# A change to a kernel

A Trainium2 kernel in raw Bass for eight cores. Each change is traced through the code before it is run; then its result is given, and at the end why.

## The inputs

From the reference program:

~~~python
kernel_name = 'mk_recurrent_d2_jaxref_r8_a1a90c'
~~~

The reference program's inputs, by name, type and shape, before any split over the cores:

~~~text
L0_attn_x: float32 [4, 1024, 128]
L0_attn_g1: float32 [128]
L0_attn_b1: float32 [128]
L0_attn_Wqkv_a: float32 [128, 384]
L0_attn_bqkv_a: float32 [384]
L0_attn_Wp_a: float32 [128, 128]
L0_attn_bp_a: float32 [128]
L0_attn_Wqkv_s: float32 [128, 384]
L0_attn_bqkv_s: float32 [384]
L0_attn_Wo_s: float32 [128, 128]
L0_attn_bo_s: float32 [128]
L0_attn_Wo: float32 [128, 128]
L0_attn_bo: float32 [128]
L0_attn_gm: float32 [128]
L0_attn_bm: float32 [128]
L0_attn_W1: float32 [128, 512]
L0_attn_b1m: float32 [512]
L0_attn_W2: float32 [512, 128]
L0_attn_b2m: float32 [128]
L0_ffn_W_fc: float32 [512, 128]
L0_ffn_ln_w: float32 [512]
L0_ffn_ln_b: float32 [512]
L0_ffn_W_proj: float32 [128, 512]
L1_attn_wq: float32 [1024, 128]
L1_attn_wk: float32 [1024, 128]
L1_attn_wv: float32 [1024, 128]
L1_attn_wo: float32 [128, 1024]
L1_ffn_w_gate: float32 [352, 128]
L1_ffn_w_up: float32 [352, 128]
L1_ffn_w_down: float32 [128, 352]
~~~

## The kernel

This version passes the check below. Parts that the changes do not touch are left out, as marked.

~~~python
from contextlib import ExitStack
import numpy as np
import concourse.bass as bass
from concourse import mybir
F32 = mybir.dt.float32
F32R = mybir.dt.float32r
BF16 = mybir.dt.bfloat16
I32 = mybir.dt.int32
ALU = mybir.AluOpType
ACT = mybir.ActivationFunctionType
X = mybir.AxisListType.X
NB, L, C = 1, 1024, 128
NCORES, NSEQ = 8, 4
P = 128
T = L // P
# ... lines 16 to 22 left out
WIN_SCALE = float(np.float32(1) / np.sqrt(np.float32(E0)))
L1_SCALE = float(E1) ** -0.5
NEG = -1e30
LN_EPS = 1e-5
C_ID, C_KLE, C_JGT, C_BLK, C_CAUS, C_SELA, C_SELB, C_HM, C_HMS, C_H4, C_PICK = (
    0, 128, 256, 384, 512, 768, 896, 1024, 1032, 1040, 1044)
C_N = 1046
W_QKVA, W_QKVS, W_PA, W_OS, W_O, W_1, W_2, W_FC, W_PROJ = 0, 384, 768, 896, 1024, 1152, 1664, 2176, 2688
W_N = 3200
V_G1, V_B1, V_BQA, V_BKA, V_BQS, V_BKS, V_BPA, V_BOS, V_GM, V_BM, V_B1M, V_LNW, V_LNB = (
    0, 1, 2, 3, 4, 5, 6, 7, 8, 9, 10, 14, 18)
V_N = 22
R_BV, R_BO, R_B2 = 0, 256, 384
R_N = 512
JOBS = (
    [("xaT", "a", 0), ("ka", "v", 1), ("qa", "v", 2), ("ks", "a", 3)]
    + [(f"KT{t}", "av"[t % 2], t) for t in range(4)]
    + [("qs", "a", 0)]
    + [(f"QT{t}", "av"[t % 2], (t + 1) % 4) for t in range(4)]
    + [("xnT", "v", 1), ("v0", "v", 3), ("v1", "v", 2),
     ("sumT0", "a", "b4"), ("mixed0", "v", "b0"), ("sumT1", "a", "b5")]
    + [("fT_00", "a", "b1"), ("fT_10", "a", "b2"), ("mixed1", "v", "b3"), ("fT_20", "v", "b6"), ("fT_30", "v", "b7")]
    + [(f"fT_{f}1", "aavv"[f], ("b1", "b2", "b6", "b7")[f]) for f in range(FB)]
    + [("ffn0", "a", "b4"), ("hT0", "v", "b0"), ("ffn1", "a", "b5"), ("hT1", "v", "b3")]
    + [(f"w1_{f}0", "a", ("b1", "b2", "b6", "b7")[f]) for f in range(FB)]
    + [(f"w1_{f}1", "a", ("b4", "b5", "b1", "b2")[f]) for f in range(FB)]
    + [("mlp0", "v", "b0"), ("mlp1", "v", "b3"), ("x1T0", "a", "b0"), ("x1T1", "a", "b3")]
)
JOB = {name: k for k, (name, _, _) in enumerate(JOBS)}
def drained_count(k):
    return sum(1 for _, e, _ in JOBS[:k + 1] if e == JOBS[k][1])
def banks_of(k):
    where = JOBS[k][2]
    return (int(where[1]),) if isinstance(where, str) else (2 * where, 2 * where + 1)
def before_on_banks(k):
    last = {max((i for i in range(k) if n in banks_of(i)), default=None) for n in banks_of(k)}
    return sorted(last - {None})
class Signal:
    def __init__(self, sem, per_seq, before=0):
        self.sem, self.per_seq, self.before = sem, per_seq, before
    def __call__(self, b, count):
        return self.sem, b * self.per_seq + (self.before + count)
TQ = T // 2
SLOTS = (3, 2, 1, 0)
WIDTH = [2 * P * (j + 1) for j in range(TQ)]
P_AT = [sum(WIDTH[:j]) for j in range(TQ)]
GROUPS = (((4, 2), (5, 2)), ((6, 3), (2, 1)), ((7, 3), (3, 1)), ((0, 0),), ((1, 0),))
NG = len(GROUPS)
NPT = 3
# ... lines 72 to 78 stand in the diff
def v_tiles_of(i):
    return range(V_AHEAD + 2 * (i - 1), V_AHEAD + 2 * i) if 1 <= i <= (V_ALL - V_AHEAD) // 2 else range(0)
def ring_order():
    uses = [("k", 0, 0), ("k", 0, 1), ("q", 0)]
    for i in range(NPAIR + 2):
        p, r, more = i - 1, i - 2, i + 1 < NPAIR
        pair = 0 <= p < NPAIR
        uses += [("rd", r), ("t", r, 3, 0)] if r >= 0 else []
        uses += [("t", p, 0, 0)] if pair else []
        uses += [("k", i + 1, 1)] if more else []
        uses += [("out", 1)] if r == NPAIR - 1 else []
        uses += [("t", p, 1, 0), ("t", p, 1, 1)] if pair else []
        uses += [("v", m) for m in range(4)] if i == 0 else []
        uses += [("out", 0)] if r == NPAIR // 2 - 1 else []
        uses += [("t", p, 2, 0), ("t", p, 2, 1)] if pair else []
        uses += [("q", i + 1), ("k", i + 1, 0)] if more else []
        uses += [("t", p, 0, 1)] if pair else []
        uses += [("v", m) for m in range(4, V_AHEAD)] if i == 0 else []
        uses += [("t", p, 4, 1), ("t", p, 4, 0), ("t", p, 3, 1)] if pair else []
        uses += [("v", m) for m in v_tiles_of(i)]
        uses += [("x", name) for name in X_AT.get(i, ())]
    return uses
VPAD = 24 + 32 * H0
RING = ring_order()
RING_AT = {use: at for at, use in enumerate(RING)}
RING_BANKS = (4, 5, 7)
T_ORDER = ((0, 1, 2, 4, 3), (1, 2, 0, 4, 3))
HALF = TQ // 2 * FI
WN = 2 * 3 * P + FI
FP4_STEPS = 18
FP4_BEFORE = 4
def program(nc, x, head_w, wv_t, wo_t, wtab, vtab, rtab, ctab, w_gate, w_up, w_down, out):
    with ExitStack() as ctx:
        def sb(name, shape, dt=F32):
            return ctx.enter_context(nc.sbuf_tensor(name, shape, dt))
        def sem(name):
            return ctx.enter_context(nc.semaphore(name))
        def sig(name, per_seq, before=0):
            return Signal(sem(name), per_seq, before)
        cst = sb("cst", [P, C_N])
        vec = sb("vec", [P, V_N])
        row = sb("row", [P, R_N])
        ident = cst[:, C_ID:C_ID + P]
        hmask = cst[:, C_HM:C_HM + HH]
        hmask_s = cst[:, C_HMS:C_HMS + HH]
        gmask = cst[:, C_H4:C_H4 + GH]
        ident_b = sb("ident_b", [P, P], BF16)
        causal_b = sb("causal_b", [P, 2 * P], BF16)
        sel = [cst[:, C_SELA:C_SELA + P], cst[:, C_SELB:C_SELB + P]]
# ... lines 128 to 140 left out
        xn = sb("xn", [P, T, C])
        xa = sb("xa", [P, T, C])
        tmp = sb("tmp", [P, T, C])
# ... lines 144 to 149 left out
        x1 = sb("x1", [P, T, C])
# ... lines 151 to 153 left out
        wnat = xn[:, 0:2 * 3, :].rearrange("p (k t) c -> p k t c", k=2)
        wdn_rest = sb("wdn_rest", [P, FI - 2 * P])
        wstage = ((xn[:, :, :].rearrange("p t c -> p (t c)"), slice(0, T * C)), (wdn_rest[:, :], slice(T * C, WN)))
# ... lines 157 to 177 left out
        rd_wide = tmp[:, TQ:T, :].rearrange("p t (h e) -> p t h e", h=2)
        qsc = sb("qsc", [P, 2, 4 * (WN // QB)])
        sg = x1[:, :, :].rearrange("p t c -> p (t c)")[:, 0:2 * FI].rearrange("p (k n) -> p k n", k=2)
        qfm = [w[:, k * GH:(k + 1) * GH, :] for k in range(2) for w in (x1, s0, gate)]
# ... lines 182 to 207 left out
        if True:
            def sb1(name, shape, dt=F32):
                return ctx.enter_context(nc.sbuf_tensor(name, shape, dt))
            kT_hi, kT_lo = ([sb1(f"kT_{part}{k}", [P, L], F32R) for k in range(2)] for part in ("hi", "lo"))
            qT_hi, qT_lo = ([sb1(f"qT_{part}{k}", [P, TQ * P], F32R) for k in range(2)] for part in ("hi", "lo"))
# ... lines 213 to 215 left out
            fa, fs, fy, fz0, fz1 = (sb1(f"fp4_{k}", [P, WN]) for k in "asyzw")
# ... lines 217 to 229 left out
        rdT, xqT = (hw_flat[:, k * 512:(k + 1) * 512] for k in range(2, 4))
        xnq = xa[:, TQ:T, :]
        xdq = xa[:, 0:TQ, :]
        x1q = s0[:, 0:TQ, :]
# ... lines 234 to 342 left out
        xnq_ready = sem("xnq_ready")
        x1q_ready = sem("x1q_ready")
# ... lines 345 to 392 left out
        def _(sp):
# ... lines 394 to 408 left out
            sp.dma_start(xn[:, 6:8, :].rearrange("p t c -> p (t c)"), w_down[:, 0:2 * P]).then_inc(wstage_in, 16)
# ... lines 410 to 414 left out
        def _(pool):
# ... lines 416 to 424 left out
            def rstd(b, k, dst, src):
                pool.wait_ge(*stat_in(b, k + 1))
                pool.tensor_tensor(dst, src, mhalf[:, :], ALU.pow).then_inc(rstd_out.sem, 1)
# ... lines 428 to 434 left out
            pool.tensor_scalar(wq, wq, WIN_SCALE, 0.0, ALU.mult, ALU.add).then_inc(wq_scaled, 1)
# ... lines 436 to 444 left out
            for b in range(NB):
                pool.wait_ge(row_in, 16)
                drained(pool, b, "xaT")
                pool.tensor_tensor(xa[:, :, :], xn[:, :, :], row[:, R_BO:R_BO + C].unsqueeze(1)
                                   .broadcast_to([P, T, C]), ALU.add).then_inc(xb_ready.sem, 1)
# ... lines 450 to 476 left out
                def state_sum(n):
                    if n == 1:
                        pool.wait_ge(*kv_out(b, 2))
                        pool.tensor_copy(state[:, 1, :], tmp[:, 0, :]).then_inc(state_step.sem, 1)
                    else:
                        pool.wait_ge(*state_step(b, n - 1))
                        pool.tensor_tensor(state[:, n, :], state[:, n - 1, :], tmp[:, n - 1, :], ALU.add)\
                            .then_inc(state_step.sem, 1)
                def lin_values(n):
                    if n < 5:
                        pool.wait_ge(*win_pv(b, T - 1 if n < 2 else T))
                    else:
                        pool.wait_ge(*lin_pv(b, n - 4))
                    pool.tensor_copy(pad_heads(lin_pad[n % 5]), val[:, n, C:2 * C].rearrange("p (h e) -> p h e", e=E0))\
                        .then_inc(lin_padded.sem, 1)
                def lin_mask(n):
                    pool.wait_ge(*lin_raw(b, n + 1))
                    to = am[(4 * n + 3) % 8]
                    pool.tensor_tensor(to, to, cst[:, C_KLE:C_KLE + P].unsqueeze(1).broadcast_to([P, GH, P]), ALU.mult)\
                        .then_inc(lin_own.sem, 1)
                pad_values(0)
                for n in range(T):
                    for u in range(4 * n, 4 * n + 3):
                        win_mask(u)
                    if n + 1 < T:
                        pad_values(n + 1)
                    win_mask(4 * n + 3)
                    if n == 4:
                        pool.wait_ge(*scan_out(b, 4))
                        pool.tensor_tensor(z2[:, :], z0[:, :], qf[:, :], ALU.mult).then_inc(den_in.sem, 1)
                    elif n == 6:
                        pool.wait_ge(*den_rec(b, 1))
                        pool.tensor_copy(lin_rd, z1[:, P:2 * P].rearrange("p (t h) -> p t h", h=H0).unsqueeze(3)
                                         .broadcast_to([P, T, H0, E0])).then_inc(den_wide.sem, 1)
                    if n in (1, 2, 3, 5, 6, 7):
                        mask_queries(n - 1 - (n > 4))
                for n in range(5):
                    lin_values(n)
                state_sum(1)
                for n in range(T):
                    lin_mask(n)
                    if n + 2 < T:
                        state_sum(n + 2)
                    if n < 2:
                        mask_queries(n + 6)
                    if 5 <= n + 4 < T:
                        lin_values(n + 4)
                    if n == 5:
                        rstd(b, 2, hst[:, 4, :], hst[:, 3, :])
                for a in range(2):
                    rstd_half(3 + a, a)
                pick = [cst[:, C_PICK + k:C_PICK + k + 1] for k in range(2)]
                fown = [0]
                def flink(ins):
                    fown[0] += 1
                    ins.then_inc(f_own, 1)
                    pool.wait_ge(f_own, fown[0])
                def own_blocks(dst, src):
                    flink(pool.tensor_scalar(tmp[:, 0:TQ, :], src[:, 0::2, :], pick[0], None, ALU.mult))
                    flink(pool.tensor_scalar(tmp[:, TQ:T, :], src[:, 1::2, :], pick[1], None, ALU.mult))
                    return pool.tensor_tensor(dst, tmp[:, 0:TQ, :], tmp[:, TQ:T, :], ALU.add)
                fp4_chain = (5.0, "double", 3.5, "add", 2.5, "add", "double", "sum",
                             0.75, "step", 1.25, "step", 1.75, "step")
                def fp4_step(part, n):
                    size = (WN, TQ * C, HALF, HALF)[part]
                    nb = WN // QB
                    fa_, fs_, fy_ = fa[:, 0:size], fs[:, 0:size], fy[:, 0:size]
                    b3 = lambda ap: ap.rearrange("p (n q) -> p n q", q=QB)
                    scale = lambda k: qsc[:, k, part * nb:part * nb + size // QB].unsqueeze(2)\
                        .broadcast_to([P, size // QB, QB])
                    if n == 0:
                        pool.wait_ge(fp4_abs, 2 * (part + 1))
                        pool.wait_ge(fp4_scale, part + 1)
                        flink(pool.tensor_tensor(b3(fa_), b3(fa_), scale(1), ALU.mult))
                    elif n == 1:
                        flink(pool.tensor_tensor(b3(fs_), b3(fs_), scale(0), ALU.mult))
                    elif n == 2:
                        flink(pool.tensor_scalar(fy_, fa_, 0.25, None, ALU.is_gt))
                    elif n < FP4_STEPS - 1:
                        op = fp4_chain[n - 3]
                        if op == "double":
                            flink(pool.tensor_tensor(fz0[:, 0:size], fz0[:, 0:size], fz0[:, 0:size], ALU.add))
                        elif op == "add":
                            flink(pool.tensor_tensor(fz0[:, 0:size], fz0[:, 0:size], fz1[:, 0:size], ALU.add))
                        elif op == "sum":
                            flink(pool.tensor_tensor(fy_, fy_, fz0[:, 0:size], ALU.add))
                        elif op == "step":
                            flink(pool.tensor_tensor(fy_, fy_, fz1[:, 0:size], ALU.add))
                        else:
                            flink(pool.tensor_scalar((fz0 if n == 3 else fz1)[:, 0:size], fa_, op, None, ALU.is_gt))
                    else:
                        dst = wdq if part == 0 else (
                            xdq if part == 1 else hh[:, (part - 2) * 2:(part - 1) * 2, :]).rearrange("p t n -> p (t n)")
                        pool.tensor_tensor(dst, fy_, fs_, ALU.mult).then_inc(fp4_done, 1)
                for n in range(FP4_STEPS):
                    if n == FP4_BEFORE:
# ... lines 573 to 583 stand in the diff
        def _(act):
            act.dma_start(vec[:, :], vtab).then_inc(vec_in, 16)
            act.dma_start(cst[:, :], ctab).then_inc(cst_in, 16)
            act.dma_start(wts[:, 0:W_PA], wtab[:, 0:W_PA]).then_inc(qkv_in, 16)
            act.dma_start(row[:, :], rtab.partition_broadcast(P)).then_inc(row_in, 16)
            act.wait_ge(cst_in, 16)
            act.wait_ge(vec_in, 16)
            for dst, src, n in ((ident_b, C_ID, P), (causal_b, C_CAUS, 2 * P)):
                act.activation(dst[:, :], cst[:, src:src + n], ACT.Copy).then_inc(set_a, 1)
            act.wait_ge(wts_in, 16)
            id4 = ident.rearrange("p (g t e) -> p t g e", t=4, e=E0)
            act.wait_ge(zero_reps, 1)
            for k, reps_of in enumerate(((0, 1), (2, 3), (0, 2), (1, 3))):
                to = pick_rep[:, k, :, :].rearrange("p t (g r e) -> p t g r e", r=4, e=E0)
                for rep in reps_of:
                    act.activation(to[:, :, :, rep, :], id4, ACT.Copy).then_inc(reps, 1)
            for k, w in enumerate((W_FC, W_PROJ)):
                act.activation(gate[:, 4 * k:4 * k + 4, :].rearrange("p t c -> p (t c)"), wts[:, w:w + FF], ACT.Abs,
                               accum_out=rsum[:, k:k + 1]).then_inc(abs_sums, 1)
            act.wait_ge(set_v, 5)
            for b in range(NB):
                def full(name):
                    act.wait_ge(*filled(b, JOB[name] + 1))
                full("xaT")
                act.activation(xaT[:, :], jflat("xaT"), ACT.Identity, bias=vec[:, V_B1:V_B1 + 1],
                               scale=vec[:, V_G1:V_G1 + 1]).then_inc(by_a.sem, 1)
                def features(job, neg_part, pos_part, bias, minus_bias, scale):
                    full(job)
                    act.activation(neg_part[:, :], jflat(job), ACT.Relu, bias=minus_bias, scale=-scale)\
                       .then_inc(feat_neg.sem, 1)
                    act.activation(pos_part[:, :], jflat(job), ACT.Relu, bias=bias, scale=scale).then_inc(by_a.sem, 1)
                    act.wait_ge(*feat_neg(b, 1 if job == "ks" else 2))
                    act.activation(neg_part[:, :], neg_part[:, :], ACT.Exp, scale=-1.0).then_inc(feat_exp.sem, 1)
                def split_hi_part(name, hi, bias):
                    full(name)
                    act.activation(hi[:, :], jflat(name), ACT.Identity, bias=bias).then_inc(split_hi.sem, 1)
                def copy_rep(name, dst):
                    full(name)
                    act.activation(dst[:, :], jflat(name), ACT.Copy).then_inc(by_a.sem, 1)
                split_hi_part("ka", ka_hi, vec[:, V_BKA:V_BKA + 1])
                split_hi_part("qa", qa_hi, bqa_s[:, 0:1])
                features("ks", z2, z3, vec[:, V_BKS:V_BKS + 1], bks_neg[:, 0:1], 1.0)
                copy_rep("KT0", KT[0])
                copy_rep("KT2", KT[2])
                features("qs", z0, z1, bqs_s[:, 0:1], bqs_neg[:, 0:1], WIN_SCALE)
                copy_rep("QT0", QT[0])
                copy_rep("QT2", QT[2])
                def win_whole(u):
                    act.wait_ge(*win_tr(b, u + 1))
# ... lines 633 to 709 left out
                def ln_squares(k, src):
                    act.wait_ge(*ln_mean(b, k + 1))
                    for t in range(4 * (k % 2), 4 * (k % 2) + 4):
                        ins = act.activation(tmp[:, t, :], src[:, t, :], ACT.Square, bias=st[:, 1, t:t + 1],
# ... lines 714 to 723 left out
                for dst, func in ((fa, ACT.Abs), (fs, ACT.Sign)):
                    for src, at in wstage:
                        ins = act.activation(dst[:, at], src, func)
# ... lines 727 to 745 left out
                ln_squares(2, x1)
                weights_part(0)
                weights_part(1)
                ln_squares(3, x1)
# ... lines 750 to 754 left out
                act.activation(xqT, bank(6), ACT.Copy).then_inc(xq_ready, 1)
# ... lines 756 to 779 left out
                    if p:
                        act.wait_ge(o_ready, p)
                    act.activation(rdT, ring_bank("rd", p), ACT.Copy).then_inc(rT_ready, 1)
                def fp4_parts(part):
                    act.wait_ge(fp4_done, part)
                    if part == 1:
                        src, size = xnq.rearrange("p t n -> p (t n)"), TQ * C
                        act.wait_ge(xnq_ready, 1)
                    else:
                        src, size = hh[:, (part - 2) * 2:(part - 1) * 2, :].rearrange("p t n -> p (t n)"), HALF
                        act.wait_ge(x_by_v, 2 * (part - 1))
                    act.activation(fa[:, 0:size], src, ACT.Abs).then_inc(fp4_abs, 1)
                    act.activation(fs[:, 0:size], src, ACT.Sign).then_inc(fp4_abs, 1)
                def ffn_part(name):
                    if name[0] == "u":
                        return
                    src = ring_bank("x", name)
                    act.wait_ge(x_full, X_JOBS.index(name) + 1)
                    if name == "xqT":
                        act.activation(xaT[:, 0:TQ * P], src, ACT.Copy).then_inc(x_by_a, 1)
                    elif name[0] == "w":
                        k = int(name[1])
                        n = min(P, FI - k * P)
                        for a in range(2):
                            act.activation(wgT[:, a, k * P:k * P + n], src[:, a * P:a * P + n], ACT.Copy)
                        act.activation(wdT[0:n, k, :], src[0:n, 2 * P:3 * P], ACT.Copy).then_inc(x_by_a, 1)
                    elif name == "down":
                        act.activation(gate[:, 0:TQ, :], src.rearrange("p (t c) -> p t c", t=TQ), ACT.Silu).then_inc(x_by_a, 1)
                    elif name[0] == "g":
                        if name == "g0":
                            act.wait_ge(x1q_ready, 1)
                        act.activation(sg[:, int(name[1]) % 2, :], src[:, 0:FI], ACT.Silu).then_inc(x_by_a, 1)
                    else:
                        k = int(name[3])
                        n = min(P, FI - k * P)
                        act.activation(hqT[k][0:n, :], src[0:n, :], ACT.Copy).then_inc(x_by_a, 1)
                k_hi_part(0, 0)
                k_hi_part(0, 1)
                q_hi_part(0)
                for i in range(NPAIR + 2):
                    p, r, now, more = i - 1, i - 2, i < NPAIR, i + 1 < NPAIR
                    behind = 0 <= p < NPAIR
                    if r >= 0:
                        rdenT_part(r)
                        pt_part(r, 3)
                    if behind:
                        pt_part(p, 0)
                    if more:
                        k_hi_part(i + 1, 1)
# ... lines 829 to 834 stand in the diff
                        v_part(0)
                        v_part(2)
                    if behind:
                        pt_part(p, 2)
                    if now:
                        exp(i, 1, 0)
                        exp(i, 1, 1)
                    if more:
                        q_hi_part(i + 1)
                        k_hi_part(i + 1, 0)
                    if now:
                        exp(i, 2, 0)
                        exp(i, 2, 1)
                        exp(i, 3, 0)
                        exp(i, 3, 1)
                    if i == 0:
                        v_part(4)
                        v_part(6)
                    if behind:
                        pt_part(p, 4)
# ... lines 855 to 865 stand in the diff
        @block.vector
        def _(dve):
            own = [0]
            def bc(ap, n):
                return ap.unsqueeze(2).broadcast_to([P, ap.shape[1], n])
            def bcm(ap, n):
                return ap.unsqueeze(1).broadcast_to([P, n, ap.shape[1]])
            def slink(ins):
                own[0] += 1
                ins.then_inc(v_own, 1)
                dve.wait_ge(v_own, own[0])
            def center_step(link, src, step):
                if step == 0:
                    link(dve.tensor_reduce(st[:, 0, :], src, X, ALU.add))
                    link(dve.tensor_scalar(st[:, 1, :], st[:, 0, :], -1.0 / C, None, ALU.mult))
                if step == 1:
                    link(dve.tensor_tensor(xc[:, :, :], src, bc(st[:, 1, :], C), ALU.add))
                if step == 2:
                    link(dve.tensor_tensor(tmp[:, :, :], xc[:, :, :], xc[:, :, :], ALU.mult))
                if step == 3:
                    link(dve.tensor_reduce(st[:, 6, :], tmp[:, :, :], X, ALU.add))
                if step == 4:
                    dve.tensor_scalar(st[:, 2, :], st[:, 6, :], 1.0 / C, LN_EPS, ALU.mult, ALU.add)\
                       .then_inc(stat_in.sem, 1)
            def center(link, b, k, src):
                for step in range(5):
                    center_step(link, src, step)
                dve.wait_ge(*rstd_out(b, k + 1))
            def fp4_scales(link, part, *srcs):
                at = part * (WN // QB)
                first = at
                for src in srcs:
                    n = src.shape[1] * src.shape[2] // QB
                    link(dve.tensor_reduce(qsc[:, 0, at:at + n], src.rearrange("p t (n q) -> p (t n) q", q=QB), X,
                                           ALU.max, apply_absolute_value=True))
                    at += n
                sc, rs = qsc[:, 0, first:at], qsc[:, 1, first:at]
                link(dve.tensor_scalar(sc, sc, 1.0 / 6.0, 1e-12, ALU.mult, ALU.max))
                link(dve.reciprocal(rs, sc))
                dve.tensor_scalar(sc, sc, 0.5, None, ALU.mult).then_inc(fp4_scale, 1)
            def scale_xn(link, b):
                dve.wait_ge(*rstd_out(b, 1))
                dve.tensor_tensor(xn[:, :, :], xc[:, :, :], bc(st[:, 3, :], C), ALU.mult).then_inc(xn_ready.sem, 1)
                link(dve.tensor_tensor(st[:, 1, :], st[:, 3, :], st[:, 3, :], ALU.mult))
                link(dve.scalar_tensor_tensor(st[:, 7, :], st[:, 6, :], 1.0 / C, st[:, 1, :], ALU.mult, ALU.mult))
                dve.tensor_scalar(st[:, 4, :], st[:, 7, :], LN_EPS, None, ALU.add).then_inc(stat_in.sem, 1)
            def scale_xa(b):
                dve.wait_ge(*rstd_out(b, 2))
                dve.wait_ge(*xn_ready(b, 1))
                dve.tensor_tensor(xa[:, :, :], xn[:, :, :], bc(st[:, 5, :], C), ALU.mult).then_inc(xn_ready.sem, 1)
# ... lines 916 to 925 left out
            dve.tensor_tensor(bsum[:, :], vec[:, V_BPA:V_BPA + 1], vec[:, V_BOS:V_BOS + 1], ALU.add).then_inc(set_v, 1)
            dve.wait_ge(set_pe, 1)
            slink(dve.tensor_scalar(half[:, 0:2], bank(7)[:, 0:2], 1.0 / (FF * C), 1e-6, ALU.mult, ALU.add))
# ... lines 929 to 932 left out
            for b in range(NB):
                own[0] = 0
                def link(ins):
# ... lines 936 to 940 left out
                def split_lo_part(k, name, lo, hi, bias):
                    dve.wait_ge(*split_hi(b, k))
                    dve.scalar_tensor_tensor(lo[:, :], jflat(name), bias, hi[:, :], ALU.add, ALU.subtract)\
                       .then_inc(by_v.sem, 1)
                def copy_rep(name, dst):
                    full(name)
                    dve.tensor_copy(dst[:, :], jflat(name)).then_inc(by_v.sem, 1)
                def feature(k, pos_part, ee, ff):
                    dve.wait_ge(*feat_exp(b, k))
                    dve.scalar_tensor_tensor(ff[:, :], ee[:, :], 0.0001, pos_part[:, :], ALU.add, ALU.add)\
# ... lines 951 to 962 left out
                for k in range(2):
                    full(f"v{k}")
                    dve.tensor_tensor(val[:, 4 * k:4 * k + 4, :],
                                      jflat(f"v{k}").rearrange("p (t n) -> p t n", n=2 * C),
                                      bcm(row[:, R_BV:R_BV + 2 * C], 4), ALU.add).then_inc(by_v.sem, 1)
# ... lines 968 to 980 left out
                def win_norm(n):
                    dve.wait_ge(*win_pv(b, n + 1))
                    link(dve.reciprocal(rden_w[:, :], bank(7)[:, P:2 * P]))
                    dve.tensor_tensor(winT[:, n * P:(n + 1) * P], bank(7)[:, 0:P], rden_w[:, :], ALU.mult)\
                       .then_inc(win_out.sem, 1)
                def kv_evac(k):
                    dve.wait_ge(*kv_full(b, k + 1))
                    m = 4 - k
                    dve.tensor_tensor(tmp[:, 4 * k:4 * k + m, :], bank(6)[:, 0:m * P].rearrange("p (t c) -> p t c", t=m),
# ... lines 990 to 1005 left out
                for n in range(T + 1):
# ... lines 1007 to 1013 left out
                    if n < 4:
# ... lines 1015 to 1017 left out
                        dve.tensor_tensor_scan(z0[:, at], kf[:, at], kf[:, at], z0[:, at.start - 1:at.start] if n else 0.0,
                                               ALU.add, ALU.bypass).then_inc(scan_out.sem, 1)
                    if n in (3, 4):
                        kv_evac(n - 3)
                    if n == 5:
                        dve.wait_ge(*den_full(b, 1))
                        dve.tensor_scalar(z1[:, 0:P], bank(6)[:, 0:P], 1e-6, None, ALU.add).then_inc(den_out.sem, 1)
# ... lines 1025 to 1032 left out
                for n in range(T + 1):
# ... lines 1034 to 1038 left out
                    if n == 2:
                        dve.wait_ge(wstage_in, 16 * 6)
                        fp4_scales(link, 0, xn[:, :, :], wdn_rest[:, :].unsqueeze(1))
# ... lines 1042 to 1046 left out
                    if n == 5:
                        dve.wait_ge(*hid_sq(b, 1))
                        dve.tensor_scalar(hst[:, 3, :], hst[:, 2, :], 1.0 / FF, LN_EPS, ALU.mult, ALU.add)\
# ... lines 1050 to 1055 left out
                def ln_mean_part(src, a):
                    at = half_of(a)
                    link(dve.tensor_reduce(st[:, 0, at], src[:, at, :], X, ALU.add))
                    dve.tensor_scalar(st[:, 1, at], st[:, 0, at], -1.0 / C, None, ALU.mult).then_inc(ln_mean.sem, 1)
                def ln_var_part(k, a):
                    at = half_of(a)
                    dve.wait_ge(*ln_sq(b, k + 1))
                    dve.tensor_scalar(st[:, 2, at], st[:, 6, at], 1.0 / C, LN_EPS, ALU.mult, ALU.add)\
                       .then_inc(stat_in.sem, 1)
                def ln_norm_part(k, dst, src, a):
                    dve.wait_ge(*rstd_out(b, 4 + k))
                    for t in range(4 * a, 4 * a + 4):
                        ins = dve.tensor_scalar(dst[:, t, :], src[:, t, :], st[:, 1, t:t + 1], st[:, 3, t:t + 1],
                                                ALU.add, ALU.mult)
                    ins.then_inc(xn_ready.sem, 1)
                def mixed_part(a):
                    at = half_of(a)
                    full(f"mixed{a}")
                    dve.tensor_tensor(s0[:, at, :], jtiles(f"mixed{a}"), xa[:, at, :], ALU.add).then_inc(by_v.sem, 1)
                    drained(dve, b, f"mixed{a}")
                    ln_mean_part(s0, a)
                def gated_part(a):
                    at = half_of(a)
                    drained(dve, b, f"ffn{a}")
                    link(dve.tensor_tensor(tmp[:, at, :], s0[:, at, :], gate[:, at, :], ALU.mult))
                    link(dve.tensor_tensor(s0[:, at, :], tmp[:, at, :], xs[:, at, :], ALU.add))
                def mlp_part(a):
                    at = half_of(a)
                    full(f"mlp{a}")
                    dve.tensor_tensor(tmp[:, at, :], jtiles(f"mlp{a}"), gate[:, at, :], ALU.mult).then_inc(by_v.sem, 1)
                    drained(dve, b, f"mlp{a}")
                    link(dve.tensor_tensor(x1[:, at, :], tmp[:, at, :], s0[:, at, :], ALU.add))
                    ln_mean_part(x1, a)
                for t in range(4, T):
                    dve.tensor_scalar(hid[:, t, :], hid[:, t, :], hst[:, 1, t:t + 1], hst[:, 4, t:t + 1],
                                      ALU.add, ALU.mult).then_inc(hid_norm_v.sem, 1)
                dve.wait_ge(*xb_ready(b, 1))
                def scaled_part(name, dst, scale, bias):
                    full(name)
                    dve.tensor_scalar(dst, jflat(name), vec[:, scale:scale + 1], vec[:, bias:bias + 1], ALU.mult, ALU.add)\
                       .then_inc(by_v.sem, 1)
                def feature_part(f, a):
                    scaled_part(f"fT_{f}{a}", hidT[:, f, a * 512:(a + 1) * 512], V_LNW + f, V_LNB + f)
                def normed_part(a):
                    scaled_part(f"hT{a}", xaT[:, a * 512:(a + 1) * 512], V_GM, V_BM)
                mixed_part(0)
                mixed_part(1)
                feature_part(2, 0)
                ln_var_part(0, 0)
                feature_part(3, 0)
                ln_norm_part(0, xa, s0, 0)
                feature_part(2, 1)
                ln_var_part(1, 1)
                feature_part(3, 1)
                normed_part(0)
                ln_norm_part(1, xa, s0, 1)
                normed_part(1)
                dve.wait_ge(*xn_ready(b, 4))
                link(dve.tensor_tensor(s0[:, :, :], s0[:, :, :], bcm(row[:, R_B2:R_B2 + C], T), ALU.add))
                gated_part(0)
                gated_part(1)
                dve.wait_ge(fp4_abs, 2)
                mlp_part(0)
                ln_var_part(2, 0)
                mlp_part(1)
                ln_norm_part(2, xn, x1, 0)
                ln_var_part(3, 1)
                ln_norm_part(3, xn, x1, 1)
                def k_lo_part(i, a):
                    dve.wait_ge(k_hi, k_count(i, a))
                    at = slice(a * 512, (a + 1) * 512)
                    dve.tensor_tensor(kT_lo[i % 2][:, at], ring_bank("k", i, a), kT_hi[i % 2][:, at], ALU.subtract)\
                       .then_inc(k_lo, 1)
                def q_lo_part(i):
                    dve.wait_ge(q_hi, i + 1)
                    dve.scalar_tensor_tensor(qT_lo[i % 2][:, :], ring_bank("q", i), L1_SCALE, qT_hi[i % 2][:, :],
                                             ALU.mult, ALU.subtract).then_inc(q_lo, 1)
                def row_max(i, n, h):
                    j = SLOTS[n]
                    dve.wait_ge(s_full, (i * TQ + n) * 2 + h + 1)
                    dve.tensor_reduce(nm1[:, i % 2, h, j:j + 1], scores_of(j, h), X, ALU.max, negate=True).then_inc(s_max, 1)
                def row_rden(p):
                    dve.wait_ge(s_exp, (p + 1) * 2 * TQ)
                    if p == 0:
                        dve.wait_ge(x1q_ready, 1)
                    link(dve.reciprocal(rd1[:, :, :], dn1[:, p % 2, :, :]))
                    dve.tensor_copy(rd_wide, rd1[:, :, :].rearrange("p h j -> p j h").unsqueeze(3)
                                    .broadcast_to([P, TQ, 2, E1])).then_inc(r_ready, 1)
                def pt_part(p, g):
                    n = p * NG + g
                    dve.wait_ge(t_full[1], t_count(p, g, 1))
                    if n >= NPT:
                        dve.wait_ge(pv_done, n - NPT + 1)
                    dve.tensor_copy(pt[n % NPT][1], ring_bank("t", p, g, 1)).then_inc(t_b, 1)
                def out_part(p):
                    dve.wait_ge(rT_ready, p + 1)
                    dve.wait_ge(pv_done, (p + 1) * NG)
                    if p == NPAIR // 2:
                        dve.wait_ge(out_half, 1)
                    dve.tensor_tensor(oT[p % 4], bank(6), rdT, ALU.mult).then_inc(o_ready, 1)
                def v_part(m):
                    dve.wait_ge(v_full, m + 1)
                    dve.tensor_copy(vall[m // T][:, m % T, :, :].rearrange("p h e -> p (h e)"), ring_bank("v", m))\
                       .then_inc(v_by_v, 1)
                def ffn_part(name):
                    if name[0] == "u":
                        t = int(name[1])
                        dve.wait_ge(x_full, X_JOBS.index(name) + 1)
                        dve.wait_ge(x_by_a, X_BY_A.index(f"g{t}") + 1)
                        dve.tensor_tensor(hh[:, t, :], ring_bank("x", name)[:, 0:FI], sg[:, t % 2, :], ALU.mult)\
                           .then_inc(x_by_v, 1)
                k_lo_part(0, 0)
                k_lo_part(0, 1)
                q_lo_part(0)
                for i in range(NPAIR + 2):
                    p, r, now, more = i - 1, i - 2, i < NPAIR, i + 1 < NPAIR
                    behind = 0 <= p < NPAIR
                    if now:
                        row_max(i, 0, 0)
                        row_max(i, 0, 1)
                    if more:
                        k_lo_part(i + 1, 1)
                    if r >= 0:
                        out_part(r)
                    if behind:
                        pt_part(p, 1)
                    if i == 0:
                        v_part(1)
                        v_part(3)
                    if r == NPAIR // 2 - 1:
                        dve.wait_ge(out_full, 1)
                        dve.tensor_copy(acc, ring_bank("out", 0).rearrange("p (t c) -> p t c", t=TQ)).then_inc(out_half, 1)
                    if now:
                        row_max(i, 1, 0)
                        row_max(i, 1, 1)
                    if behind:
                        pt_part(p, 2)
                        pt_part(p, 0)
                    if more:
                        q_lo_part(i + 1)
                    if now:
                        row_max(i, 2, 0)
                        row_max(i, 2, 1)
                    if more:
                        k_lo_part(i + 1, 0)
                    if now:
                        row_max(i, 3, 0)
                        row_max(i, 3, 1)
# ... lines 1204 to 1211 stand in the diff
                        row_rden(p)
                    for m in v_tiles_of(i):
                        if m % 2:
# ... lines 1215 to 1221 stand in the diff
                dve.wait_ge(x_by_a, len(X_BY_A))
                dve.wait_ge(out_half, 1)
                dve.wait_ge(x1q_ready, 1)
                link(dve.tensor_tensor(tmp[:, 0:TQ, :], acc, gate[:, 0:TQ, :], ALU.mult))
                link(dve.tensor_tensor(resid, tmp[:, 0:TQ, :], x1q, ALU.add))
                dve.wait_ge(out_full, 2)
                last = ring_bank("out", 1).rearrange("p (t c) -> p t c", t=TQ)
                link(dve.tensor_tensor(tmp[:, 0:TQ, :], last, gate[:, 0:TQ, :], ALU.mult))
                dve.tensor_tensor(xdq, tmp[:, 0:TQ, :], resid, ALU.add).then_inc(ready, 1)
        @block.tensor
        def _(pe):
            def mm(o, lhsT, rhs, start=True, stop=True, **kw):
                return pe.matmul(o, lhsT, rhs, start=start, stop=stop, **kw)
            pe.wait_ge(cst_in, 16)
            pe.wait_ge(pool_const, 7)
            pe.wait_ge(abs_sums, 2)
            mm(bank(7)[:, 0:2], ones[:, :], rsum[:, :]).then_inc(set_pe, 1)
            for b in range(NB):
                def begin(name):
                    for k in before_on_banks(JOB[name]):
                        drained(pe, b, JOBS[k][0])
                def end(ins):
                    ins.then_inc(filled.sem, 1)
                def transpose_tiles(name, src):
                    begin(name)
                    for t in range(T):
                        ins = pe.transpose(jtiles(name)[:, t, :], src[:, t, :], ident)
                    end(ins)
                def wide(name, lhsT, rhs):
                    begin(name)
                    for a in range(2):
                        ins = mm(jflat(name)[:, a * 512:(a + 1) * 512], lhsT, rhs[:, a * 512:(a + 1) * 512])
                    end(ins)
                pe.wait_ge(*xn_ready(b, 2))
                transpose_tiles("xaT", xa)
                drained(pe, b, "xaT")
                pe.wait_ge(qkv_in, 16)
                def replicate(name, t, k, hi, lo):
                    begin(name)
                    for a in range(2):
                        at = slice(a * 512, (a + 1) * 512)
                        mm(jflat(name)[:, at], pick_rep[:, k, t, :], hi[:, at], stop=False)
                        ins = mm(jflat(name)[:, at], pick_rep[:, k + 1, t, :], lo[:, at], start=False)
                    end(ins)
                wide("ka", wts[:, W_QKVA + C:W_QKVA + 2 * C], xaT)
                pe.wait_ge(wq_scaled, 1)
                wide("qa", wts[:, W_QKVA:W_QKVA + C], xaT)
                pe.wait_ge(set_v, 8)
                wide("ks", wts[:, W_QKVS + C:W_QKVS + 2 * C], xaT)
# ... lines 1271 to 1278 left out
                transpose_tiles("xnT", xn)
# ... lines 1280 to 1319 left out
                def win_sum(n, at, values, probs_of, first, last):
                    for j in range(GH):
                        for g in range(4):
                            ins = mm(bank(7)[32 * g:32 * g + 32, at:at + P], values(GH * g + j),
                                     probs_of[(4 * n + 2 * (g // 2) + j // 2) % 6][:, 2 * (g % 2) + j % 2, :],
                                     start=first and j == 0,
# ... lines 1326 to 1481 left out
                def transpose_half(name, a, src, normed):
                    begin(f"{name}{a}")
                    pe.wait_ge(*xn_ready(b, normed))
                    for t in range(4 * a, 4 * a + 4):
                        ins = pe.transpose(jtiles(f"{name}{a}")[:, t % 4, :], src[:, t, :], ident)
# ... lines 1487 to 1533 left out
                def proj_q(i):
                    mm(take("q", i), wqkT[:, 0, i, :], xqT).then_inc(q_full, 1)
# ... lines 1536 to 1609 left out
                def ffn(name):
# ... lines 1611 to 1618 left out
                    elif name == "xqT":
# ... lines 1620 to 1629 left out
                    elif name[0] in "gu":
                        t = int(name[1])
                        if name == "g0":
                            pe.wait_ge(x_by_a, X_BY_A.index("xqT") + 1)
# ... lines 1634 to 1641 left out
                def select_queries(*slots):
                    for j in slots:
                        for k in range(2):
                            ins = mm(bank(6)[:, j * P:(j + 1) * P], xn[:, 2 * j + k, :], sel[k], start=(k == 0), stop=(k == 1))
# ... lines 1646 to 1652 left out
                transpose_half("x1T", 0, xn, 5)
# ... lines 1654 to 1656 left out
                transpose_half("x1T", 1, xn, 6)
# ... lines 1658 to 1662 left out
                for i in range(NPAIR + 2):
# ... lines 1664 to 1716 left out
                    for name in X_AT.get(i, ()):
                        ffn(name)
                project_out(1, 7)
def kernel(**inputs):
# ... lines 1721 to 1738 left out
    def ctab(half):
        first, second = one * (half == 0), one * (half == 1)
        tri, full = (f > p) * np.float32(NEG), np.full((P, P), np.float32(NEG))
        return np.concatenate([
            (p == f) * one, (p <= f) * one, (f > p) * one, (p // E0 == f // E0) * one,
            tri if half == 0 else tri * 0, full if half == 0 else tri,
            (p == f) * first, (p == f) * second,
            (p % 64 // E0 == f[:, 0:HH]) * one, (p % 64 // E0 == f[:, 0:HH]) * np.float32(WIN_SCALE),
            (p % 32 // E0 == f[:, 0:GH]) * one, np.full((P, 1), first), np.full((P, 1), second)],
# ... lines 1748 to 1762 left out
~~~

## The check

Each version is built for the chip and then run in the instruction-level simulator with its race detector on. The run must end, and the outputs must be finite and agree with the reference within bounds. A version can fail by a data race, a semaphore race, a deadlock, NaN or inf, wrong values, a read of memory that it has not written, or a refusal by the build. The simulator fills memory that was never written with NaN and refuses most reads of bytes that still belong to an earlier tile.

## Change 1, to the kernel above

~~~diff
--- before.py
+++ after.py
@@ -72,7 +72,7 @@
 NPAIR = H1 // 2
 PW = 2 * E1
 V_ALL, V_AHEAD = 2 * T, T
-X_AT = {1: ("w0", "w1", "w2"), 2: ("xqT",), 3: ("g0", "u0", "g1", "u1", "g2", "u2", "g3", "u3"),
+X_AT = {2: ("w0", "w1", "w2"), 3: ("xqT",), 4: ("g0", "u0", "g1", "u1", "g2", "u2", "g3", "u3"),
         7: ("hqT0", "hqT1", "hqT2"), 8: ("down",)}
 X_JOBS = [name for names in X_AT.values() for name in names]
 X_BY_A = [name for name in X_JOBS if name[0] != "u"]
@@ -573,11 +573,12 @@
                         for a in range(2):
                             rstd_half(5 + a, a)
                         pool.wait_ge(*xn_ready(b, 6))
-                        own_blocks(xnq, xn).then_inc(xnq_ready, 1)
-                        pool.wait_ge(xnq_ready, 1)
                     fp4_step(0, n)
-                own_blocks(x1q, x1).then_inc(x1q_ready, 1)
+                own_blocks(xnq, xn).then_inc(xnq_ready, 1)
+                pool.wait_ge(xnq_ready, 1)
                 for part in range(1, 4):
+                    if part == 2:
+                        own_blocks(x1q, x1).then_inc(x1q_ready, 1)
                     for n in range(FP4_STEPS):
                         fp4_step(part, n)
         @block.scalar
@@ -829,6 +830,8 @@
                     if now:
                         exp(i, 0, 0)
                         exp(i, 0, 1)
+                    if i == 2:
+                        fp4_parts(1)
                     if behind:
                         pt_part(p, 1)
                     if i == 0:
@@ -855,11 +858,9 @@
                     for m in v_tiles_of(i):
                         if m % 2 == 0:
                             v_part(m)
-                    if i == 1:
-                        fp4_parts(1)
                     for name in X_AT.get(i, ()):
                         ffn_part(name)
-                    if i == 3:
+                    if i == 4:
                         fp4_parts(2)
                     if i == 5:
                         fp4_parts(3)
@@ -1204,8 +1205,6 @@
                     if i == 0:
                         v_part(5)
                         v_part(7)
-                        dve.wait_ge(xnq_ready, 1)
-                        fp4_scales(link, 1, xnq)
                     if behind:
                         pt_part(p, 4)
                         pt_part(p, 3)
@@ -1215,7 +1214,10 @@
                             v_part(m)
                     for name in X_AT.get(i, ()):
                         ffn_part(name)
-                    if i == 3:
+                    if i == 1:
+                        dve.wait_ge(xnq_ready, 1)
+                        fp4_scales(link, 1, xnq)
+                    if i == 4:
                         for k in range(2):
                             dve.wait_ge(x_by_v, 2 * (k + 1))
                             fp4_scales(link, 2 + k, hh[:, 2 * k:2 * k + 2, :])
~~~

### Trace

1. The diff, hunk by hunk.
 a. `X_AT`: `w0..w2` move from trip 1 to 2, `xqT` from 2 to 3, `g0..u3` from 3 to 4. This reorders `RING` (banks 4, 5, 7) and the PE, ACT and DVE `ffn` calls.
 b. Pool: `own_blocks(xnq, xn)` moves from before step `FP4_BEFORE` of part 0 to after part 0. `own_blocks(x1q, x1)` moves from before part 1 to between parts 1 and 2. Buffers: `tmp`, `xa[:, 4:8]`, `s0[:, 0:4]`. Semaphores: `f_own`, `xnq_ready`, `x1q_ready`.
 c. ACT: `fp4_parts(1)` moves from the end of trip 1 to trip 2, after `exp(2, 0, ...)`.
 d. ACT: `fp4_parts(2)` moves from trip 3 to trip 4.
 e. DVE: the wait on `xnq_ready` and `fp4_scales(link, 1, xnq)` leave trip 0.
 f. DVE: that pair enters at the end of trip 1, after the `ffn_part` loop. The scales of parts 2 and 3 move from trip 3 to 4.

2. `X_AT`. The order of `X_JOBS` is the dictionary's value order and stays w, xqT, g/u, hqT, down, so `X_JOBS.index(name) + 1` and `X_BY_A.index` keep their numbers. `ring_order` reads the same table, as do the loops `for name in X_AT.get(i, ())` on PE, ACT and DVE, so all agree. The `take` helper is left out. No number here disagrees.

3. Do parts 2 and 3 still find their inputs? ACT in trip 4 runs `ffn_part` for g0..g3, then `fp4_parts(2)`, which waits `x_by_v` at 2. DVE raises `x_by_v` in its own trip 4 at u0 and u1, which wait for `x_by_a` from g0 and g1. ACT issues those before its wait. `fp4_parts(3)` in trip 5 waits for 4, raised by u2 and u3 in trip 4. The scales in DVE trip 4 come after the u jobs. This ordering is consistent.

4. The moved `own_blocks(xnq, xn)`. It reads `xn` after `pool.wait_ge(*xn_ready(b, 6))`, which stays inside part 0 at step 4, ahead of it in Pool order. It uses `tmp` as scratch, and each half is linked by `flink`, a wait on `f_own`, so the final add sees both halves. The Trainium skill's GPSIMD page warns that consecutive Pool instructions do not order the eight cores; here the accesses stay on the same partitions and carry waits anyway. The scratch `tmp` remains Pool's until something on DVE writes it, which leads to the next question.

5. Who else writes `tmp` in that window? `rd_wide = tmp[:, TQ:T, :]`, written by `row_rden`. That function holds `if p == 0: dve.wait_ge(x1q_ready, 1)`, which keeps DVE away from Pool's scratch until `own_blocks(x1q, x1)` ends. `sg` aliases `x1`, and ACT's g0 also has `act.wait_ge(x1q_ready, 1)`. The memory is guarded by the waits. Their cost is that `x1q_ready` is now needed at a particular point of the DVE queue, so its supplier has to be traced.

6. What does `x1q_ready` need on Pool? Order after the change: part 0 steps 0..17, `own_blocks(xnq, xn)` giving `xnq_ready` = 1, then `part = 1`, steps 0..17, then `part = 2`, whose first act is `own_blocks(x1q, x1).then_inc(x1q_ready, 1)`. Step 0 of part 1 executes `pool.wait_ge(fp4_abs, 2 * (part + 1))`, that is 4, and `pool.wait_ge(fp4_scale, part + 1)`, that is 2. Both waits stand before `x1q_ready` on the same queue. Before the change, `own_blocks(x1q, x1)` came ahead of them.

7. Who raises `fp4_scale` to 2? Part 0's `fp4_scales(link, 0, ...)` ends with one increment, giving 1. The second comes from `fp4_scales(link, 1, xnq)`, ending in `.then_inc(fp4_scale, 1)`. It now stands under `if i == 1:` after the `ffn_part` loop of DVE trip 1.

8. What does DVE meet first in trip 1? With `i = 1`, `p = 0` and `behind` is true. The order is `row_max(1, 0, ..)`, `k_lo_part(2, 1)`, `pt_part(0, 1)`, further maxima and copies, then `pt_part(0, 4)`, `pt_part(0, 3)`, `row_rden(0)`, then the v tiles of trip 1, then `ffn_part`, then the scales. The line `row_rden(p)` is line 1212, directly after `pt_part(p, 3)` under `if behind:`, so it runs with `p = 0` in trip 1. It waits `s_exp` at 8 and then `x1q_ready` at 1.
 Values at that point: `x1q_ready` = 0, `fp4_scale` = 1. DVE stops at `x1q_ready`; Pool stops in part 1 step 0 short of `fp4_scale` = 2, whose only printed source is behind DVE's stopped instruction. The cycle is DVE → `x1q_ready` → Pool → `fp4_scale` → DVE. In the old code the scales ran in trip 0 and Pool produced `x1q` before part 1, so neither edge existed.

9. Could the queue order save it? Waits sit in each engine's own instruction stream, and the PSUM page of the Trainium skill calls the VectorE and GpSimdE queues strict FIFO, so DVE cannot take the scales ahead of the wait, nor Pool the block copy ahead of its wait.

10. Is there a second closed loop? Pool first waits `fp4_abs` at 4. Part 0 gives 2, as `dve.wait_ge(fp4_abs, 2)` also expects. The other two come from `fp4_parts(1)`, now in ACT trip 2. ACT trip 2 has `r = 0` and begins with `rdenT_part(0)`, which copies `ring_bank("rd", 0)`. That block is the transposed `rd_wide`, signalled by `r_ready` from `row_rden(0)`; the PE side and the start of `rdenT_part` are left out. On that reading ACT also waits behind DVE, so Pool stops already at `fp4_abs`. The verdict does not need this loop.

11. Another source of `x1q_ready` or `fp4_scale`? Every printed increment is the one named; left-out lines are not guessed at, and the passing order needed none.

12. Weighing. Semaphore counts for the g/u jobs and the aliases of `tmp`, `x1` and `s0` show no earlier race, since the guards remain in place. The wait cycle of step 8 holds on every schedule and is reached in pair trip 1, ahead of any output. The forecast is that the run stops there with DVE, Pool and then ACT and PE waiting for ever.

Verdict before the run: it deadlocks (chance of passing: 3 in 100).

### Result

The version deadlocked.

~~~text
DeadlockException: Deadlock detected!
simulate(): machine quiescent with 24 timeline(s) still parked — deadlock:
  core 0 I-1007: parked on SemWait { wait: SyncWait { sync_type: semaphore, id: 176, ant_name: Some("rden_transposed"), wait_mode: sem_ge_imm, wait_value: Some(1), wait_reg: None }, receive_overhead_ns: 8 }
  core 0 I-1823: parked on SemWait { wait: SyncWait { sync_type: semaphore, id: 199, ant_name: Some("x1q_ready"), wait_mode: sem_ge_imm, wait_value: Some(1), wait_reg: None }, receive_overhead_ns: 7 }
  core 0 I-331: parked on SemWait { wait: SyncWait { sync_type: semaphore, id: 200, ant_name: Some("fp4_abs_sign"), wait_mode: sem_ge_imm, wait_value: Some(4), wait_reg: None }, receive_overhead_ns: 8 }
[cut]
~~~

## Trying a fix

Steps 8 and 10 found it. `x1q_ready` at 1 is DVE in `row_rden(0)`; `fp4_abs_sign` at 4 is Pool in part 1, step 0; `rden_transposed` at 1 is likely ACT in `rdenT_part(0)`. Forming `x1q` before part 1 removes Pool's edge and keeps the `tmp` guard.

~~~diff
--- before.py
+++ after.py
@@ -577,7 +577,6 @@
                 own_blocks(xnq, xn).then_inc(xnq_ready, 1)
                 pool.wait_ge(xnq_ready, 1)
+                own_blocks(x1q, x1).then_inc(x1q_ready, 1)
                 for part in range(1, 4):
-                    if part == 2:
-                        own_blocks(x1q, x1).then_inc(x1q_ready, 1)
                     for n in range(FP4_STEPS):
                         fp4_step(part, n)
~~~

After part 0 Pool needs nothing from pair trip 1 to raise `x1q_ready`, so DVE reaches its scales and ACT reaches `fp4_parts(1)`. `tmp` is reused only after the wait on `xnq_ready`; no count changes. What remains is the later `xnq` copy: DVE lost its wait in trip 0, so a left-out alias of `xn` or `xa` could race. The later jobs rest on left-out PE lines too. Passing is likely. Chance of passing: 82 in 100.

The patched version passed the check.

The run confirms that forming `x1q` before part 1 ends the deadlock, and that the later `xnq` copy and jobs bring no fault the check finds; the left-out aliases stay unread, and the patched version was not run on a chip. It is a cure. It gives up one part of the change, putting `x1q` off behind part 1. `own_blocks(x1q, x1)` could also stand before `own_blocks(xnq, xn)`, with a wait between them for `tmp`, if `row_rden(0)` also waited on `xnq_ready` before it writes `tmp`; that was not run.

## Why change 1 failed

The rule, from the code, is that a wait holds its engine's later instructions. A signal that another engine needs early must therefore not stand behind waits which that engine's own later work supplies, directly or through a third engine. In the passing kernel `own_blocks(x1q, x1)` stood before the part loop and needed nothing of part 1, so the wait in `row_rden(0)` was harmless. A chip would hang on the same waits (not run).

The trace in hindsight. The forecast was right, and steps 6, 7 and 10 hold. Step 8 is false where it says "Pool stops in part 1 step 0 short of `fp4_scale` = 2": `pool.wait_ge(fp4_abs, 2 * (part + 1))` stands first, and the message shows it parked at 4. Step 10 put this right, but called that loop not needed; it is the one the message prints, while step 8's is closed behind it. Step 10 rested on the left-out start of `rdenT_part`, and the parked `rden_transposed` wait likely bears its reading out. Both loops are gone from the patched version, since Pool raises `x1q_ready` before it needs either count of part 1.

To carry over. When a producer is moved later on one engine's queue, list every wait it now stands behind and follow each supplier; a wait kept only for shared scratch can close the loop.
